# Point-cloud block: curve sorting, neighbour attention, normalisation, gated feed-forward

A Trainium2 kernel in raw Bass, and a series of changes to it. Each change is traced through the code, then its result is given.

The kernel ranks points along space-filling curves by pairwise comparisons, then runs four passes, two layers over two halves of the batch, of 43 steps with 12 points each, the last one padded. In every step Pool forms neighbour differences, PE makes scores, transposes, values and products in PSUM banks, ScalarE takes the exponentials and copies `atT` and `val` out of PSUM, and DVE does the softmax reductions and the final maximum. `pipeline` emits six direct steps, then `Fori` loops cut where spare work is inserted, then the tail, and `k` is the parity that selects one of two buffers. Each engine runs its own queue, and counting semaphores such as `v_sb`, `y_psum` and `ys_done`, raised once per step, order the engines against each other. `freed` waits until the consumer of an earlier step has released a buffer.

## The inputs

The reference program's inputs, by name, type and shape:

~~~text
x: float32 [8, 32, 512]
ctx_4096: float32 [8, 512, 512]
L0_xattn_W_lin1: float32 [64, 256]
L0_xattn_b_lin1: float32 [64]
L0_xattn_W_lin2: float32 [64, 256]
L0_xattn_b_lin2: float32 [64]
L0_xattn_W_conv1: float32 [32, 64]
L0_xattn_W_conv2: float32 [64, 64]
L0_xattn_W_conv3: float32 [32, 128]
L0_attn_bv_q: float32 [4, 128]
L0_attn_bv_k: float32 [4, 128]
L0_attn_bv_v: float32 [4, 128]
L0_ffn_w12: float32 [1024, 512]
L0_ffn_b12: float32 [1024]
L0_ffn_w3: float32 [512, 512]
L0_ffn_b3: float32 [512]
~~~

## The kernel

This version passes the check below. Parts that the changes do not touch are left out, as marked.

~~~python
from contextlib import ExitStack
from math import log, sqrt
import numpy as np
import concourse.bass as bass
from concourse import mybir
from concourse.alu_op_type import AluOpType as ALU
ACT = mybir.ActivationFunctionType
AX = mybir.AxisListType
F32 = mybir.dt.float32
F16 = mybir.dt.float16
BF16 = mybir.dt.bfloat16
I32 = mybir.dt.int32
B, C, N = 8, 32, 512
BH = 4
HALVES = B // BH
M = 4
K = 10
HEADS = 4
BITS = 10
NT = N // 128
EPS = 1e-5
G = 12
ROWS = G * K
SPAN = G + K - 1
COLS = HEADS * SPAN
STEPS = -(-N // G)
NPAD = STEPS * G
LEFT = K // 2
SW = 528
HEAD_SCALE = 1.0 / sqrt(32.0)
W_SCALE = 1024.0
PERMS = ([2, 0, 3, 1], [1, 3, 0, 2])
OUTS = (32, 64)
LAST_ROWS = (N - (STEPS - 1) * G) * K
def constants():
    def short(a):
        return (a.astype(np.float32).view(np.uint32) & np.uint32(0xFFFF0000)).view(np.float32)
# ... lines 38 to 52 left out
    return {
# ... lines 54 to 58 left out
        "c_iota": np.tile(np.arange(N, dtype=np.float16), (128, 1)),
        "c_causal": ((s // C == t // C) & (s <= t)).astype(np.float32),
        "c_rows3": np.stack([np.ones(B * N), -np.ones(B * N), np.tile(np.arange(N) % 256, B)]).astype(np.float32),
        "c_n": np.tile((q[:, None] % 16) * 32 + np.arange(32), (1, 2)).astype(np.int32),
    }
def build(nc, d):
    ctx = ExitStack()
    with ctx:
        def sb(name, shape, dt):
            return ctx.enter_context(nc.sbuf_tensor(name, shape, dt))
        def sem(name):
            return ctx.enter_context(nc.semaphore(name))
        bank = [ctx.enter_context(nc.psum_tensor(f"bank{i}", [128, 512], F32)) for i in range(8)]
        q_dram = nc.dram_tensor("q_scratch", (3, B * N), I32, kind="Internal").ap()
        chunk_dram = nc.dram_tensor("chunk_scratch", (4, 2, B * N), BF16, kind="Internal").ap()
        split_dram = nc.dram_tensor("split_scratch", (2, 2, B * N), F32, kind="Internal").ap()
# ... lines 75 to 90 left out
        X = sb("X", [128, HALVES, N], F32)
        FX = sb("FX", [128, HALVES, N], F32)
# ... lines 93 to 117 left out
        VW = HEADS * (SW - 3)
        SET = 2 * BH * HEADS * SW + 2 * BH * SW + 2 * BH * NPAD
        AREA = 2 * M * NT * N + 2 * SET + 4 * VW
        arena = sb("arena", [128, AREA], BF16)
        KN = 2 * B * N
        LA, RA, LB, RB = (arena[0:r, i * KN:(i + 1) * KN] for i, r in enumerate((6, 6, 4, 4)))
        def carver(v, at):
            def take(count, dt=F32):
                nonlocal at
                n = count * (2 if dt == F32 else 1)
                at += n
                return v[:, at - n:at].bitcast(dt)
            return take
# ... lines 131 to 146 left out
        def words(v):
            return v[:, 0:3 * 2 * 32].bitcast(I32).rearrange("p (w a j) -> p w a j", w=3, a=2)
# ... lines 149 to 169 left out
        xnT = take(4 * 256).rearrange("p (a n) -> p a n", a=4)
        gate = take(4 * 256).rearrange("p (a n) -> p a n", a=4)
        x4T = take(4 * 256).rearrange("p (a n) -> p a n", a=4)
        outb = take(2 * N).rearrange("p (a n) -> p a n", a=2)
        res = take(2 * N).rearrange("p (a n) -> p a n", a=2)
        alpha = sb("alpha", [128, 12], F32)
        def spread(v, n):
            return bass.AP(v.tensor, v.offset, list(v.ap) + [[0, n]])
        S = {name: sem(name) for name in (
            "coords x_in consts masks ones weights q_out q_in chunk_out chunk_in split_out split_in rows_in0 rows_in1 rows_in2 rows_in3 "
            "bind_in ffn_w frep0 frep1 stored "
            "coords_scaled chunks_done split_done own_psum own_ready cmp_ready act_counted low_ready dve_counted ranked "
            "folded fold_taken zeroed ident16_ready "
            "dve_link act_link pool_link "
            "f0_ready f1_ready f2_ready fT_psum fT_hi fT_lo onehot sorted_psum sorted_sb key_hi key_lo "
            "cen_done z_psum z_ready vT_psum vT_hi vT_lo "
            "x_main edge_done x_ready sc_ready mx_done d_ready e_ready sum_done r_ready a_ready aT_psum aT_sb "
            "v_psum v_sb y_psum ys_done ymax_done "
            "var_ready std_ready "
            "h3_psum x_updated att_in att_T att_Tc att_sc att_sg att_m att_o ffn_x ffn_T ffn_Tc "
            "ffn_h ffn_g ffn_x4 ffn_o out_ready").split()}
        block = ctx.enter_context(nc.Block())
        def chain(eng, name):
            count = [0]
            def link(ins):
                count[0] += 1
                ins.then_inc(S[name], 1)
                eng.wait_ge(S[name], count[0])
            return link
        PEEL = 6
        def pipeline(eng, step, lag, inserts):
            def insert(t):
                for work in inserts.get(t, ()):
                    work()
            for t in range(PEEL):
                step(t, t % 2)
                insert(t)
            end = STEPS - 1
            cuts = [PEEL] + [t + 1 for t in sorted(inserts) if PEEL <= t < end - 1] + [end]
            for lo, hi in zip(cuts, cuts[1:]):
                with eng.Fori(lo // 2, hi // 2) as i:
                    step(2 * i, 0)
                    step(2 * i + 1, 1)
                insert(hi - 1)
            for t in range(end, STEPS + lag):
                step(t, t % 2)
        def features_ready(eng, u, l):
            eng.wait_ge(S["f0_ready" if l == 0 else "f1_ready"], 1 if l == 0 else u + 1)
        def live(t):
            return not isinstance(t, int) or 0 <= t < STEPS
        def freed(eng, s, name, lag=2):
            if not isinstance(s, int) or s >= lag:
                eng.wait_ge(S[name], s + 1 - lag)
        def past(eng, q, name, each=1):
            if q >= 2:
                eng.wait_ge(S[name], each * STEPS * (q - 1))
        NWEIGHTS = 23
        PASSES = [(u, l) for l in range(2) for u in range(HALVES)]
        Z_BEFORE = [0, 1, 2, 4, 6]
        VC = 5
        VCW = VW // VC
        PREP = 11
        AFTER = 10
        def features(u, l):
            return FX[:, u, :] if l == 0 else F1[:, u, :]
        def spare_work(p, first, prepare, after):
            plan = dict(first)
            if p + 1 < len(PASSES):
                for j in range(PREP):
                    plan[7 + 2 * j] = [lambda j=j: prepare(p + 1, j)]
            else:
                for j in range(AFTER):
                    plan[7 + 2 * j] = [lambda j=j: after(0, j)]
            return plan
        def window(base, n0, step_list):
            v = base[:, bass.ds(n0, 1)]
            return bass.AP(v.tensor, v.offset, [v.ap[0]] + step_list)
        def by_head(v):
            return v.rearrange("p (b s h) -> p b h s", b=BH, h=HEADS)
        def heads(v):
            return v.rearrange("p (b h) -> p b h", b=BH)
        def spread(v, n):
            return bass.AP(v.tensor, v.offset, list(v.ap) + [[0, n]])
        def four(v):
            return v.rearrange("p (a n) -> p a n", a=4)
        SORT_BANK = (6, 7)
        VAL_BANK, Y_BANK = 4, 5
        @block.sync
        def _(sp):
            ctx4 = d["ctx_4096"]
            for c in range(3):
                sp.dma_start(crd[8 * c:8 * c + 8, :], ctx4[:, c, :]).then_inc(S["coords"], 16)
            for u in range(HALVES):
                sp.dma_start(X[:, u, :], d["x"][BH * u:BH * u + BH].rearrange("b c n -> (b c) n"))\
                    .then_inc(S["x_in"], 16)
            for dst, name in ((npoint, "c_n"), (ident, "c_ident"), (headmask, "c_headmask"), (iota, "c_iota")):
                sp.dma_start(dst[:, :], d[name]).then_inc(S["consts"], 16)
            sp.wait_ge(S["coords_scaled"], 1)
            sp.dma_start(q_dram.rearrange("c (b n) -> (c b) n", b=B), crq[:, :]).then_inc(S["q_out"], 16)
            sp.wait_ge(S["q_out"], 16)
            sp.dma_start(Q3[:, :, :], q_dram.rearrange("c (p j) -> p c j", j=32)).then_inc(S["q_in"], 16)
            sp.wait_ge(S["chunks_done"], 1)
            for j in range(4):
                sp.dma_start(chunk_dram[j].rearrange("m (p j) -> p m j", j=32),
                             chunks[:, j, :].rearrange("p (m j) -> p m j", m=2)).then_inc(S["chunk_out"], 16)
            sp.wait_ge(S["chunk_out"], 16 * 4)
            top = chunk_dram.rearrange("j m n -> j (m n)")
            for dst, src in ((LA[3:6, :], top[1:4, :]), (RA[0:3, :], top[1:4, :]),
                             (LB[2:3, :], top[0:1, :]), (RB[0:1, :], top[0:1, :])):
                sp.dma_start(dst, src).then_inc(S["chunk_in"], 16)
            sp.wait_ge(S["split_done"], 1)
            sp.dma_start(split_dram.rearrange("a m (p j) -> p a m j", j=32),
                         split.rearrange("p a (m j) -> p a m j", m=2)).then_inc(S["split_out"], 16)
            sp.wait_ge(S["split_out"], 16)
            flat = split_dram.rearrange("a m n -> a (m n)")
            sp.dma_start(split_rows, flat.rearrange("a (r p) -> r a p", p=128)).then_inc(S["split_in"], 16)
            for j in range(2 * B):
                if j >= 4:
                    sp.wait_ge(S["dve_counted"], j - 3)
                row = flat[:, N * j:N * j + N]
                sp.dma_start(key_rows[:, j % 4, :, :],
                             bass.AP(row.tensor, row.offset, [[0, 128], [2 * B * N, 2], [1, N]]))\
                    .then_inc(S[f"rows_in{j % 4}"], 16)
            for p, (u, l) in enumerate(PASSES):
                F = features(u, l)
                features_ready(sp, u, l)
                sp.wait_ge(S["zeroed"], 5)
                past(sp, p, "x_ready")
                for m in range(M):
                    for b in range(BH):
                        sp.dma_start(Frep[p % 2][C * m:C * m + C, b, 0:N], F[C * b:C * b + C, :])\
                            .then_inc(S[f"frep{p % 2}"], 16)
            sp.wait_ge(S["v_psum"], STEPS * 3)
            sp.wait_ge(S["x_ready"], STEPS * 3)
            for i, name in enumerate(("bv_q", "bv_k", "bv_v")):
                row = d[name].rearrange("h e -> (h e)")
                sp.dma_start(bind[:, i, :], bass.AP(row.tensor, row.offset, [[0, 128], [1, N]]))\
                    .then_inc(S["bind_in"], 16)
            b3 = d["b3"]
            sp.dma_start(b3row, bass.AP(b3.tensor, b3.offset, [[0, 128], [1, N]])).then_inc(S["bind_in"], 16)
            sp.dma_start(causal, d["c_causal"]).then_inc(S["bind_in"], 16)
            sp.dma_start(w12T, d["w12T"].rearrange("(k p) m -> p k m", p=128)).then_inc(S["ffn_w"], 16)
            sp.dma_start(w3T, d["w3T"].rearrange("(k p) m -> p k m", p=128)).then_inc(S["ffn_w"], 16)
            for u in range(HALVES):
                sp.wait_ge(S["out_ready"], u + 1)
                sp.dma_start(d["out"][BH * u:BH * u + BH].rearrange("b c n -> (b c) n"), outb[:, u, :])\
                    .then_inc(S["stored"], 16)
            sp.wait_ge(S["stored"], 16 * HALVES)
        @block.gpsimd
        def _(pool):
            g = nc.gpsimd
            for dst, r, k in ((LA[0:3], 0, 3), (RA[3:6], 1, 3), (LB[0:2], 0, 2), (RB[2:4], 1, 2), (LB[3:4], 2, 1),
                              (RB[1:2], 2, 1)):
                row = d["c_rows3"][r:r + 1, :]
                pool.dma_start(dst.rearrange("k (m n) -> k m n", m=2),
                               bass.AP(row.tensor, row.offset, [[0, k], [0, 2], [1, B * N]])).then_inc(S["ones"], 16)
            for dst, name in ((rows_ind, "c_rows"), (inner_mask, "c_inner"), (edge_mask, "c_edge")):
                pool.dma_start(dst[:, :], d[name]).then_inc(S["masks"], 16)
            for l in range(2):
                for r in range(128 // OUTS[l]):
                    pool.dma_start(wconvT[l][:, r * OUTS[l]:(r + 1) * OUTS[l]], d[f"wc{l}T"]).then_inc(S["weights"], 16)
                pool.dma_start(wlin[l], d[f"wl{l}"]).then_inc(S["weights"], 16)
                pool.dma_start(blin[l][:, :], d[f"bl{l}"].rearrange("(j a) -> j a", a=1)).then_inc(S["weights"], 16)
            g.memset(w3bd[:, :, :], 0.0).then_inc(S["pool_link"], 1)
            pool.wait_ge(S["pool_link"], 1)
            for b in range(BH):
                o = slice(C * b, C * b + C)
                r = 64 * (b % 2)
                for dst, src in ((w3bd[o, 0, o], d["w3cT"][0:C, :]), (w3bd[o, 1, o], d["w3cT"][C:2 * C, :]),
                                 (w3bd[r:r + 64, 2 + b // 2, o], d["w3cT"][2 * C:4 * C, :])):
                    pool.dma_start(dst, src).then_inc(S["weights"], 16)
            pool.dma_start(b12[:, :], d["b12"]).then_inc(S["weights"], 16)
            g.memset(z[:, :, :, N:NPAD], 0.0).then_inc(S["zeroed"], 1)
            pool.wait_ge(S["own_ready"], 1)
            def lower_differences(j, slot, half):
                pool.wait_ge(S[f"rows_in{slot}"], 16 * (j // 4) + 16)
                freed(pool, j, "dve_counted")
                for nt in range(NT):
                    g.tensor_scalar(low_dif[:, 4 * half + nt, :], key_rows[:, slot, 1, :], -1.0,
                                    own[:, 1, NT * j + nt:NT * j + nt + 1], ALU.mult, ALU.add)\
                        .then_inc(S["low_ready"], 1)
            for j in range(2 * B):
                lower_differences(j, j % 4, j % 2)
            pool.wait_ge(S["ranked"], 1)
            for k in range(2):
                g.memset(Sx[k][:, :, 0:LEFT], 0.0)
                g.memset(Sx[k][:, :, LEFT + N + 4:SW], 0.0).then_inc(S["zeroed"], 1)
                g.memset(Frep[k][:, :, N:NPAD], 0.0).then_inc(S["zeroed"], 1)
            for p, (u, l) in enumerate(PASSES):
                base = STEPS * p
                sx, fr = Sx[p % 2], Frep[p % 2]
                def form_x(t, k):
                    s = base + t
                    freed(pool, s, "sc_ready")
                    if isinstance(t, int) and t == 0:
                        pool.wait_ge(S[f"frep{p % 2}"], 16 * 16 * (p // 2 + 1))
                        pool.wait_ge(S["sorted_sb"], 2 * BH * (p + 1))
                    src = window(sx[:, 0, :], G * t, [[SW, BH], [1, G], [1, K]])
                    cen = window(fr[:, 0, :], G * t, [[NPAD, BH], [1, G], [0, K]])
                    out = xq[:, k, :].rearrange("p (b n i) -> p b n i", b=BH, n=G)
                    ins = g.tensor_tensor(out, src, cen, ALU.subtract)
                    if isinstance(t, int) and t == 0:
                        ins.then_inc(S["x_main"], 1)
                        pool.wait_ge(S["x_main"], p + 1)
                        for n in range(LEFT):
                            w = LEFT - n
                            ins = g.tensor_tensor(out[:, :, n, 0:w], window(sx[:, 0, :], n + K, [[SW, BH], [0, w]]),
                                                  window(fr[:, 0, :], n, [[NPAD, BH], [0, w]]), ALU.subtract)
                            if n < LEFT - 1:
                                ins.then_inc(S["edge_done"], 1)
                        pool.wait_ge(S["edge_done"], (LEFT - 1) * (p + 1))
                    ins.then_inc(S["x_ready"], 1)
                def normalise(t, k):
                    s = base + t
                    pool.wait_ge(S["r_ready"], s + 1)
                    freed(pool, s, "aT_psum")
                    g.tensor_tensor(by_head(at[0:ROWS, k, :]), by_head(ex[0:ROWS, k, :]),
                                    spread(heads(rs[0:ROWS, k, :]), SPAN), ALU.mult).then_inc(S["a_ready"], 1)
                form_x(0, 0)
                def step(t, k):
                    if not (isinstance(t, int) and t + 1 >= STEPS):
                        form_x(t + 1, 1 - k)
                    if live(t - 1):
                        normalise(t - 1, 1 - k)
                pipeline(pool, step, 1, {})
        @block.scalar
        def _(act):
            link = chain(act, "act_link")
            roots = [0]
            def root(n):
                roots[0] += 1
                act.wait_ge(S["var_ready"], roots[0])
                nc.scalar.activation(rstd[:, 0:n], mv[:, 0:n, 1], ACT.Sqrt, bias=eps_col[:, 0:1])\
                    .then_inc(S["std_ready"], 1)
            act.wait_ge(S["dve_link"], 3)
            root(2)
            act.wait_ge(S["consts"], 16 * 4)
            nc.scalar.copy(ident16[:, :], ident[:, :]).then_inc(S["ident16_ready"], 1)
            def count(j, i4):
                act.wait_ge(S["cmp_ready"], j + 1)
                for nt in range(NT):
                    ins = nc.scalar.activation(bank[i4 + nt][:, :], bank[i4 + nt][:, :], ACT.Sign,
                                               accum_out=counts[:, bass.ds(NT * j + nt, 1)])
                ins.then_inc(S["act_counted"], 1)
# ... lines 414 to 419 left out
            for l in range(2):
                O = OUTS[l]
# ... lines 422 to 432 left out
            def prepare(q, j):
                u, l = PASSES[q]
                par = q % 2
                def sorted_out(b):
# ... lines 437 to 442 left out
                    nc.scalar.copy(Sx[par][:, b, LEFT:LEFT + N], bank[SORT_BANK[b % 2]][:, :]).then_inc(S["sorted_sb"], 1)
                    act.wait_ge(S["sorted_sb"], n + 1)
                    nc.scalar.copy(Sx[par][:, b, LEFT + N:LEFT + N + 4],
                                   window(Sx[par][:, b, :], LEFT + N - 1, [[0, 4]])).then_inc(S["sorted_sb"], 1)
                    act.wait_ge(S["sorted_sb"], n + 2)
                    for h in range(HEADS):
                        ins = nc.scalar.activation(khi[par][:, b, h::HEADS], Sx[par][:, b, :], ACT.Copy,
                                                   scale=headmask[:, h:h + 1])
                    ins.then_inc(S["key_hi"], 1)
                def z_out(g):
                    act.wait_ge(S["z_psum"], Z_BEFORE[q] + g + 1)
                    past(act, q, "ys_done")
                    nc.scalar.activation(z[:, par, g, 0:N], bank[7][:, :], ACT.Identity, bias=bias[l][:, 0:1])\
                        .then_inc(S["z_ready"], 1)
                def values_high(c):
                    act.wait_ge(S["vT_psum"], VC * q + c + 1)
                    nc.scalar.copy(vT[:, par, 0, VCW * c:VCW * c + VCW], bank[6 + c % 2][:, 0:VCW])\
                        .then_inc(S["vT_hi"], 1)
# ... lines 461 to 467 left out
                elif j == 1:
                    act.wait_ge(S["fT_psum"], q + 1)
                    if q:
                        act.wait_ge(S["sorted_psum"], BH * q)
                    nc.scalar.copy(fT[:, 0, :], bank[6][:, :]).then_inc(S["fT_hi"], 1)
                elif j == 2:
                    z_out(0)
# ... lines 475 to 499 left out
            for p, (u, l) in enumerate(PASSES):
                O = OUTS[l]
                base = STEPS * p
                def step(t, k):
                    s = base + t
                    if live(t):
                        act.wait_ge(S["d_ready"], s + 1)
                        freed(act, s, "a_ready")
                        nc.scalar.activation(ex[0:ROWS, k, :], dif[0:ROWS, k, :], ACT.Exp,
                                             scale=HEAD_SCALE).then_inc(S["e_ready"], 1)
                    if live(t - 2):
                        act.wait_ge(S["aT_psum"], s - 1)
                        freed(act, s - 2, "y_psum")
                        nc.scalar.copy(atT[:, k, :], bank[2 + k][0:COLS, 0:BH * ROWS]).then_inc(S["aT_sb"], 1)
                        act.wait_ge(S["v_psum"], s - 1)
                        nc.scalar.activation(val[:, k, 0:BH * O], bank[VAL_BANK][0:COLS, 0:BH * O],
                                             ACT.Copy, scale=1.0 / W_SCALE).then_inc(S["v_sb"], 1)
                first = {1: [lambda p=p: root(PASSES[p - 1][1] + 1)]} if p else {}
                pipeline(act, step, 2, spare_work(p, first, prepare, after))
            root(2)
            for j in range(AFTER):
                after(1, j)
            for m in range(4):
                act.wait_ge(S["ffn_h"], m + 1)
                nc.scalar.activation(gate[:, m, :], bank[m][:, 0:256], ACT.Silu, bias=b12[:, m:m + 1]).then_inc(S["ffn_g"], 1)
        @block.tensor
        def _(pe):
            pe.wait_ge(S["chunk_in"], 16 * 4)
            pe.wait_ge(S["ones"], 16 * 6)
            def cols(v, start, n):
                return v[:, bass.ds(start, n)]
            def compare(j, i4):
                freed(pe, j, "act_counted")
                a = N * j
                for nt in range(NT):
                    o = bank[i4 + nt][:, :]
                    nc.tensor.matmul(o, cols(LA, a + 128 * nt, 128), cols(RA, a, N), start=True, stop=False)
                    ins = nc.tensor.matmul(o, cols(LB, a + 128 * nt, 128), cols(RB, a, N), start=False, stop=True)
                ins.then_inc(S["cmp_ready"], 1)
# ... lines 539 to 543 left out
            pe.wait_ge(S["act_counted"], 2 * B)
            pe.wait_ge(S["consts"], 16 * 4)
            pe.wait_ge(S["split_in"], 16)
            for a in range(2):
                ins = nc.tensor.transpose(bank[0][:, 64 * a:64 * a + 64], split_rows[:, a, :], ident[0:64, 0:64])
            ins.then_inc(S["own_psum"], 1)
            pe.wait_ge(S["own_ready"], 1)
            pe.wait_ge(S["weights"], 16 * NWEIGHTS)
            pe.wait_ge(S["masks"], 16 * 3)
            for l in range(2):
                O = OUTS[l]
# ... lines 555 to 571 left out
            def prepare(q, j):
                u, l = PASSES[q]
                par = q % 2
                F = features(u, l)
                def sort(b):
                    pe.wait_ge(S["onehot"], BH * q + b + 1)
                    if b >= 2:
                        pe.wait_ge(S["sorted_sb"], 2 * (BH * q + b - 2) + 1)
                    for nt in range(NT):
                        for part in range(2):
                            for m in range(M):
                                ins = nc.tensor.matmul(bank[SORT_BANK[b % 2]][C * m:C * m + C, :],
                                                       fT[:, part, 128 * nt + C * b:128 * nt + C * b + C],
                                                       perm[:, b % 2, m * NT + nt, :],
                                                       start=(nt == 0 and part == 0), stop=(nt == NT - 1 and part == 1))
                    ins.then_inc(S["sorted_psum"], 1)
                def centre(g):
                    w = slice(128 * g, 128 * g + 128)
                    nc.tensor.matmul(bank[7][:, :], wcen[l][:, w], cen32[:, :], start=True, stop=False)
                    nc.tensor.matmul(bank[7][:, :], wdif[l][:, w], F, start=False, stop=True).then_inc(S["z_psum"], 1)
                def value_columns(c):
                    n = VC * q + c
                    if c >= 2:
                        pe.wait_ge(S["vT_hi"], n - 1)
                        pe.wait_ge(S["vT_lo"], n - 1)
                    for i, (w, keys) in enumerate(((wv_hi, khi), (wv_lo, khi), (wv_hi, klo))):
                        for b in range(BH):
                            ins = nc.tensor.matmul(bank[6 + c % 2][C * b:C * b + C, 0:VCW], w[l][:, :],
                                                   keys[par][:, b, VCW * c:VCW * c + VCW], start=(i == 0), stop=(i == 2))
                    ins.then_inc(S["vT_psum"], 1)
# ... lines 602 to 633 left out
            def after(u, j):
                if j == 0:
                    pe.wait_ge(S["f2_ready"], u + 1)
                    if u == 0:
                        pe.wait_ge(S["sorted_sb"], 2 * BH * len(PASSES))
                    else:
                        pe.wait_ge(S["ffn_Tc"], 1)
# ... lines 641 to 671 left out
            for p, (u, l) in enumerate(PASSES):
                O = OUTS[l]
                base = STEPS * p
                par = p % 2
                pe.wait_ge(S["key_hi"], BH * (p + 1))
                pe.wait_ge(S["key_lo"], BH * (p + 1))
                if l == 0:
                    pe.wait_ge(S["vT_hi"], VC * (p + 1))
# ... lines 680 to 696 left out
                def turn(t, k):
                    s = base + t
                    pe.wait_ge(S["a_ready"], s + 1)
                    freed(pe, s, "aT_sb")
                    for b in range(BH):
                        ins = nc.tensor.transpose(bank[2 + k][0:COLS, ROWS * b:ROWS * b + ROWS],
                                                  at[0:ROWS, k, COLS * b:COLS * b + COLS], ident[0:ROWS, 0:ROWS])
                    ins.then_inc(S["aT_psum"], 1)
                def values(t, k):
                    s = base + t
                    freed(pe, s, "v_sb", 1)
                    o = bank[VAL_BANK][0:COLS, 0:BH * O]
                    if l == 0:
                        for a in range(2):
                            ins = nc.tensor.matmul(o, cols(vT[:, par, a, :], HEADS * G * t, COLS), ident16[:, :],
                                                   start=(a == 0), stop=(a == 1))
                    else:
                        for b in range(BH):
                            hi, lo = (cols(keys[:, b, :], HEADS * G * t, COLS) for keys in (khi[par], klo[par]))
                            for i, (w, keys) in enumerate(((wv_hi, hi), (wv_lo, hi), (wv_hi, lo))):
                                ins = nc.tensor.matmul(o[:, O * b:O * b + O], keys, w[l][:, :],
                                                       start=(i == 0), stop=(i == 2))
                    ins.then_inc(S["v_psum"], 1)
                def products(t, k):
                    s = base + t
                    pe.wait_ge(S["aT_sb"], s + 1)
                    pe.wait_ge(S["v_sb"], s + 1)
                    freed(pe, s, "ys_done", 1)
                    for b in range(BH):
                        r, c = (C * b, 0) if l == 0 else (64 * (b % 2), ROWS * (b // 2))
                        ins = nc.tensor.matmul(bank[Y_BANK][r:r + O, c:c + ROWS], val[:, k, O * b:O * b + O],
                                               atT[:, k, ROWS * b:ROWS * b + ROWS], start=True, stop=True,
                                               skip_group_check=True)
                    ins.then_inc(S["y_psum"], 1)
                def step(t, k):
                    if live(t):
                        scores(t, k)
                    if live(t - 2):
                        turn(t - 2, k)
                        values(t - 2, k)
                    if live(t - 3):
                        products(t - 3, 1 - k)
# ... lines 739 to 741 left out
            pe.wait_ge(S["ffn_Tc"], 2)
            pe.wait_ge(S["ffn_w"], 32)
            pe.wait_ge(S["ymax_done"], STEPS * len(PASSES))
            for m in range(4):
# ... lines 746 to 758 left out
        def _(dve):
# ... lines 760 to 766 left out
            def to_root(ins):
                variances[0] += 1
                ins.then_inc(S["var_ready"], 1)
            def inverse_root(n):
                dve.wait_ge(S["std_ready"], variances[0])
                link(v.reciprocal(rstd[:, 0:n], rstd[:, 0:n]))
            c1 = lambda i: cs[:, i:i + 1]
            dve.wait_ge(S["coords"], 48)
            link(v.tensor_reduce(c1(0), crd, AX.X, ALU.min))
            link(v.tensor_reduce(c1(1), crd, AX.X, ALU.max))
# ... lines 777 to 799 left out
            v.tensor_scalar(crq, crf, 0.0, top, ALU.max, ALU.min).then_inc(S["coords_scaled"], 1)
            dve.wait_ge(S["x_in"], 32)
            for u in range(HALVES):
                link(v.bn_stats(bst[:, u, 0, :], X[:, u, :]))
# ... lines 804 to 806 left out
            for u in range(HALVES):
                ins = v.tensor_scalar(FX[:, u, :], X[:, u, :], mv[:, u, 0:1], rstd[:, u:u + 1], ALU.subtract, ALU.mult)
            ins.then_inc(S["f0_ready"], 1)
            SHL, SHR, SAR = ALU.logical_shift_left, ALU.logical_shift_right, ALU.arith_shift_right
            AND, OR, XOR = ALU.bitwise_and, ALU.bitwise_or, ALU.bitwise_xor
            dve.wait_ge(S["q_in"], 16)
            for a, order in ((0, (0, 1, 2)), (1, (1, 0, 2))):
                for w in range(3):
# ... lines 815 to 818 left out
            def join(X3):
                x3, s1 = (T.rearrange("p w a j -> p (w a j)") for T in (X3, T1))
                for sh, keep in ((16, 0x030000FF), (8, 0x0300F00F), (4, 0x030C30C3), (2, 0x09249249)):
                    link(v.scalar_tensor_tensor(s1, x3, sh, x3, SHL, OR))
                    link(v.tensor_scalar(x3, s1, keep, None, AND))
                word = [X3[:, w, :, :].rearrange("p a j -> p (a j)") for w in range(3)]
                k1 = T1[:, 0, :, :].rearrange("p a j -> p (a j)")
                link(v.scalar_tensor_tensor(k1, word[0], 1, word[1], SHL, OR))
                link(v.scalar_tensor_tensor(key, k1, 1, word[2], SHL, OR))
            join(XK)
            dve.wait_ge(S["consts"], 16 * 4)
            link(v.tensor_scalar(T3[:, 0, :], key, 127, 1, AND, SHL))
            link(v.tensor_scalar(T3[:, 1, :], npoint[:, :], 8, None, SHR))
# ... lines 832 to 838 left out
            H = [XH[:, w, :, :].rearrange("p a j -> p (a j)") for w in range(3)]
# ... lines 840 to 857 left out
            for w in range(3):
                ins = v.tensor_tensor(H[w], H[w], t2, XOR)
            link(ins)
            join(XH)
            link(v.tensor_scalar(T3[:, 0, :], key, 6, None, SHR))
            link(v.tensor_scalar(T3[:, 1, :], key, 63, 9, AND, SHL))
            link(v.tensor_tensor(T3[:, 2, :], T3[:, 1, :], npoint[:, :], OR))
            v.tensor_scalar(split[:, 0, :], T3[:, 0, :], float(2 ** 15), None, ALU.mult)
            v.tensor_copy(split[:, 1, :], T3[:, 2, :]).then_inc(S["split_done"], 1)
            def count(round4, slot, half):
                j = 4 * round4 + slot
                dve.wait_ge(S[f"rows_in{slot}"], 16 * round4 + 16)
                for nt in range(NT):
                    dve.wait_ge(S["low_ready"], NT * j + nt + 1)
                    ins = v.scalar_tensor_tensor(low_dif[:, 4 * half + nt, :], key_rows[:, slot, 0, :],
                                                 own[:, 0, bass.ds(NT * j + nt, 1)], low_dif[:, 4 * half + nt, :],
                                                 ALU.subtract, ALU.is_lt,
                                                 accum_out=ranks[:, bass.ds(2 * B * NT + NT * j + nt, 1)])
                ins.then_inc(S["dve_counted"], 1)
            for r in range(4):
                count(0, r, r % 2)
            with dve.Fori(1, B // 2) as i:
                for r in range(4):
                    count(i, r, r % 2)
            dve.wait_ge(S["act_counted"], 2 * B)
            dve.wait_ge(S["dve_counted"], 2 * B)
            v.tensor_scalar(ranks[:, 0:2 * B * NT], counts[:, :], -0.5, 0.5 * (N - 1), ALU.mult, ALU.add)\
                .then_inc(S["ranked"], 1)
            dve.wait_ge(S["ranked"], 1)
            for l in range(2):
                dve.wait_ge(S["fold_taken"], 3 * l + 1)
                v.tensor_tensor(wv_lo[l][:, :], wfull[l], wback[l], ALU.subtract).then_inc(S["fold_taken"], 1)
            def prepare(q, j):
                u, l = PASSES[q]
                par = q % 2
                def one_hot(b):
                    if q or b >= 2:
                        dve.wait_ge(S["sorted_psum"], BH * q + b - 1)
                    for m in range(M):
                        for nt in range(NT):
                            r = (m * B + BH * u + b) * NT + nt
                            ins = v.tensor_scalar(perm[:, b % 2, m * NT + nt, :], iota[:, :],
                                                  ranks[:, r:r + 1], None, ALU.is_equal)
                    ins.then_inc(S["onehot"], 1)
                def keys_low(b):
                    dve.wait_ge(S["key_hi"], BH * q + b + 1)
                    for h in range(HEADS):
                        ins = v.scalar_tensor_tensor(klo[par][:, b, h::HEADS], Sx[par][:, b, :], headmask[:, h:h + 1],
                                                     khi[par][:, b, h::HEADS], ALU.mult, ALU.subtract)
                    ins.then_inc(S["key_lo"], 1)
                if j == 0:
                    one_hot(0)
                elif j == 1:
                    dve.wait_ge(S["fT_hi"], q + 1)
                    v.tensor_tensor(fT[:, 1, :], bank[6][:, :], fT[:, 0, :], ALU.subtract).then_inc(S["fT_lo"], 1)
                    one_hot(1)
                elif 3 <= j <= 6:
# ... lines 915 to 923 left out
            def finish(p):
                u, l = PASSES[p]
                inverse_root(l + 1)
                for g in range(l + 1):
                    link(v.tensor_scalar(ymax[:, g, 0:N], ymax[:, g, 0:N], mv[:, g, 0:1], rstd[:, g:g + 1],
                                         ALU.subtract, ALU.mult))
                    dst = F1[:, u, :] if l == 0 else F2[:, g, :]
                    ins = v.scalar_tensor_tensor(dst, ymax[:, g, 0:N], 0.2, ymax[:, g, 0:N], ALU.mult, ALU.max)
                ins.then_inc(S["f1_ready" if l == 0 else "f2_ready"], 1)
            def stats(src):
                link(v.bn_stats(lst[:, :], src))
                to_root(v.bn_aggr(mv[:, 0, :], lst[:, :]))
            def after(u, j):
                x = X[:, u, :]
                if j == 0 and u == 0:
                    dve.wait_ge(S["bind_in"], 16 * 5)
                    wb, sgn = (a.rearrange("p a (h e) -> p (a h) e", h=4) for a in (bind, sgb))
                    link(v.tensor_reduce(alpha[:, :], wb, AX.X, ALU.add, apply_absolute_value=True))
# ... lines 942 to 977 left out
            for p, (u, l) in enumerate(PASSES):
                base = STEPS * p
                par = p % 2
                def softmax_in(t, k):
                    s = base + t
                    sc = by_head(bank[k][0:ROWS, 0:BH * COLS])
                    dve.wait_ge(S["sc_ready"], s + 1)
                    v.tensor_reduce(heads(mx[0:ROWS, k, :]), sc, AX.X, ALU.max).then_inc(S["mx_done"], 1)
                    dve.wait_ge(S["mx_done"], s + 1)
                    freed(dve, s, "e_ready")
                    v.tensor_tensor(by_head(dif[0:ROWS, k, :]), sc,
                                    spread(heads(mx[0:ROWS, k, :]), SPAN), ALU.subtract).then_inc(S["d_ready"], 1)
                def softmax_sum(t, k):
                    s = base + t
                    dve.wait_ge(S["e_ready"], s + 1)
                    v.tensor_reduce(heads(sm[0:ROWS, k, :]), by_head(ex[0:ROWS, k, :]),
                                    AX.X, ALU.add).then_inc(S["sum_done"], 1)
                    dve.wait_ge(S["sum_done"], s + 1)
                    freed(dve, s, "a_ready")
                    v.reciprocal(rs[0:ROWS, k, :], sm[0:ROWS, k, :]).then_inc(S["r_ready"], 1)
                def outputs(t, k):
                    s = base + t
                    w = ROWS * (l + 1)
                    dve.wait_ge(S["y_psum"], s + 1)
                    if isinstance(t, int) and t == 0:
                        dve.wait_ge(S["z_ready"], Z_BEFORE[p + 1])
                    freed(dve, s, "ymax_done")
                    def by_point(a):
                        return a.rearrange("p (g n i) -> p g n i", g=l + 1, n=G)
                    v.tensor_tensor(by_point(ys[:, k, 0:w]), by_point(bank[Y_BANK][:, 0:w]),
                                    window(z[:, par, 0, :], G * t, [[NPAD, l + 1], [1, G], [0, K]]), ALU.add)\
                        .then_inc(S["ys_done"], 1)
                    dve.wait_ge(S["ys_done"], s + 1)
                    real = LAST_ROWS if isinstance(t, int) and t == STEPS - 1 else ROWS
                    for g in range(l + 1):
                        v.bn_stats(bst[:, g, bass.ds(t, 1), :], ys[:, k, ROWS * g:ROWS * g + real])
                    v.tensor_reduce(ymax[:, 0:l + 1, bass.ds(G * t, G)], by_point(ys[:, k, 0:w]),
                                    AX.X, ALU.max).then_inc(S["ymax_done"], 1)
                def step(t, k):
                    if live(t):
                        softmax_in(t, k)
                    if live(t - 1):
                        softmax_sum(t - 1, 1 - k)
                    if live(t - 4):
                        outputs(t - 4, k)
# ... lines 1023 to 1039 left out
def kernel(**inputs):
# ... lines 1041 to 1056 left out
    d = {k[3:]: nc.dram_tensor(k, a.shape, mybir.dt.from_np(a.dtype), kind="ExternalInput").ap()
         for k, a in arrays.items()}
    d["out"] = nc.dram_tensor("out", (B, C, N), F32, kind="ExternalOutput").ap()
# ... lines 1060 to 1063 left out
~~~

## The check

Each version is built for the chip and then run in the instruction-level simulator with its race detector on. The run must end, and the outputs must be finite and agree with the reference within bounds. A version can fail by a data race (a PSUM bank conflict among them), a semaphore race, a deadlock, NaN or inf, wrong values, a read of memory that it has not written, or a refusal by the build. The simulator fills memory that was never written with NaN and refuses most reads of bytes that still belong to an earlier tile.

## Change 1, to the kernel above

~~~diff
--- before.py
+++ after.py
@@ -704,8 +704,8 @@
                     ins.then_inc(S["aT_psum"], 1)
                 def values(t, k):
                     s = base + t
-                    freed(pe, s, "v_sb", 1)
-                    o = bank[VAL_BANK][0:COLS, 0:BH * O]
+                    freed(pe, s, "v_sb")
+                    o = bank[VAL_BANK][0:COLS, 256 * k:256 * k + BH * O]
                     if l == 0:
                         for a in range(2):
                             ins = nc.tensor.matmul(o, cols(vT[:, par, a, :], HEADS * G * t, COLS), ident16[:, :],
~~~

In `values`, the output in `bank[VAL_BANK]` moves to the half starting at column `256 * k`, and the wait on `v_sb` goes from one step back to two. Two things are to be checked: whether the looser wait keeps PE's writes off columns and a bank that ScalarE is still reading, and whether ScalarE's copy into `val` reads the columns that `values` wrote for that step.

`values` of step `s` now waits for `v_sb` >= `s` - 1, and for `s` = 1 `freed` emits no wait. The copy of step 0 into `val` is what raises `v_sb` to 1. PE first waits for that count in `products` of step 0, and `step` places `products(t - 3, 1 - k)` after `values(t - 2, k)`. `turn` of step 1 waits for `a_ready` >= 2, which rests on ScalarE's `Exp` of step 1, issued before the copy of step 0.

ScalarE's copy of step 0 waits for `v_psum` >= 1, which `values` of step 0 raises, so it can read bank 4, columns 0 to 127, while PE writes columns 256 to 383 for step 1. Both use partitions 0 to 83. The Trainium skill's page "PSUM — Partial Sum Buffer" makes bank and quadrant the unit that must be guarded, so separate columns give no protection.

ScalarE still reads `bank[VAL_BANK][0:COLS, 0:BH * O]` at odd steps, where `values` wrote from column 256. That second fault begins with the copy of step 1, after the unordered pair.

Verdict: it fails with a data race.

Result: the version failed with a data race.

~~~text
PsumBankConflict: PSUM bank conflict (core 0): PE WRITE(bank4) and the earlier Activation READ(bank4) both use PSUM bank 4, partitions 0-31, and nothing orders them: the earlier instruction is Activation instruction #129 and engine PE is only synchronized with Activation instructions through #126. Two engines may not access one 2048-byte PSUM bank within the same 32-partition quadrant at the same time, reads included and whether or not their bytes overlap (here partitions 0-83 on Activation and 0-83 on PE): the bank is one single-ported RAM per partition and the hardware does not arbitrate. On trn2 the NEFF runs to completion and NRT reports TRAINIUM_NC_ERROR_TYPE_PSUM_COLLISION (NRT_EXEC_COMPLETED_WITH_ERR, code 1004), a colliding read can return corrupted data and a colliding Activation or DVE write is mostly dropped; measured for every pairing of a PE write, an Activation read or write and a DVE read or write in one block, clean across quadrants and across banks. Order the two with a semaphore wait, or put them on different banks. (neuron-cc's scheduler fences such pairs, in a pass concourse does not run; Tile serializes the accesses to each PSUM bank.)
[cut]
~~~

## Change 2, to the kernel above

~~~diff
--- before.py
+++ after.py
@@ -176,8 +176,8 @@
         def spread(v, n):
             return bass.AP(v.tensor, v.offset, list(v.ap) + [[0, n]])
         S = {name: sem(name) for name in (
-            "coords x_in consts masks ones weights q_out q_in chunk_out chunk_in split_out split_in rows_in0 rows_in1 rows_in2 rows_in3 "
-            "bind_in ffn_w frep0 frep1 stored "
+            "coords x_in consts masks ones weights q_out q_in chunk_out chunk_in split_out split_in rows_in "
+            "bind_in ffn_w frep stored "
             "coords_scaled chunks_done split_done own_psum own_ready cmp_ready act_counted low_ready dve_counted ranked "
             "folded fold_taken zeroed ident16_ready "
             "dve_link act_link pool_link "
@@ -289,7 +289,7 @@
                 row = flat[:, N * j:N * j + N]
                 sp.dma_start(key_rows[:, j % 4, :, :],
                              bass.AP(row.tensor, row.offset, [[0, 128], [2 * B * N, 2], [1, N]]))\
-                    .then_inc(S[f"rows_in{j % 4}"], 16)
+                    .then_inc(S["rows_in"], 16)
             for p, (u, l) in enumerate(PASSES):
                 F = features(u, l)
                 features_ready(sp, u, l)
@@ -298,7 +298,7 @@
                 for m in range(M):
                     for b in range(BH):
                         sp.dma_start(Frep[p % 2][C * m:C * m + C, b, 0:N], F[C * b:C * b + C, :])\
-                            .then_inc(S[f"frep{p % 2}"], 16)
+                            .then_inc(S["frep"], 16)
             sp.wait_ge(S["v_psum"], STEPS * 3)
             sp.wait_ge(S["x_ready"], STEPS * 3)
             for i, name in enumerate(("bv_q", "bv_k", "bv_v")):
@@ -342,7 +342,7 @@
             g.memset(z[:, :, :, N:NPAD], 0.0).then_inc(S["zeroed"], 1)
             pool.wait_ge(S["own_ready"], 1)
             def lower_differences(j, slot, half):
-                pool.wait_ge(S[f"rows_in{slot}"], 16 * (j // 4) + 16)
+                pool.wait_ge(S["rows_in"], 16 * j + 16)
                 freed(pool, j, "dve_counted")
                 for nt in range(NT):
                     g.tensor_scalar(low_dif[:, 4 * half + nt, :], key_rows[:, slot, 1, :], -1.0,
@@ -362,7 +362,7 @@
                     s = base + t
                     freed(pool, s, "sc_ready")
                     if isinstance(t, int) and t == 0:
-                        pool.wait_ge(S[f"frep{p % 2}"], 16 * 16 * (p // 2 + 1))
+                        pool.wait_ge(S["frep"], 16 * 16 * (p + 1))
                         pool.wait_ge(S["sorted_sb"], 2 * BH * (p + 1))
                     src = window(sx[:, 0, :], G * t, [[SW, BH], [1, G], [1, K]])
                     cen = window(fr[:, 0, :], G * t, [[NPAD, BH], [1, G], [0, K]])
@@ -512,7 +512,7 @@
                         freed(act, s - 2, "y_psum")
                         nc.scalar.copy(atT[:, k, :], bank[2 + k][0:COLS, 0:BH * ROWS]).then_inc(S["aT_sb"], 1)
                         act.wait_ge(S["v_psum"], s - 1)
-                        nc.scalar.activation(val[:, k, 0:BH * O], bank[VAL_BANK][0:COLS, 0:BH * O],
+                        nc.scalar.activation(val[:, k, 0:BH * O], bank[VAL_BANK][0:COLS, 256 * k:256 * k + BH * O],
                                              ACT.Copy, scale=1.0 / W_SCALE).then_inc(S["v_sb"], 1)
                 first = {1: [lambda p=p: root(PASSES[p - 1][1] + 1)]} if p else {}
                 pipeline(act, step, 2, spare_work(p, first, prepare, after))
@@ -704,8 +704,8 @@
                     ins.then_inc(S["aT_psum"], 1)
                 def values(t, k):
                     s = base + t
-                    freed(pe, s, "v_sb", 1)
-                    o = bank[VAL_BANK][0:COLS, 0:BH * O]
+                    freed(pe, s, "v_sb")
+                    o = bank[VAL_BANK][0:COLS, 256 * k:256 * k + BH * O]
                     if l == 0:
                         for a in range(2):
                             ins = nc.tensor.matmul(o, cols(vT[:, par, a, :], HEADS * G * t, COLS), ident16[:, :],
@@ -721,9 +721,10 @@
                     s = base + t
                     pe.wait_ge(S["aT_sb"], s + 1)
                     pe.wait_ge(S["v_sb"], s + 1)
-                    freed(pe, s, "ys_done", 1)
+                    freed(pe, s, "ys_done")
                     for b in range(BH):
                         r, c = (C * b, 0) if l == 0 else (64 * (b % 2), ROWS * (b // 2))
+                        c += 256 * k
                         ins = nc.tensor.matmul(bank[Y_BANK][r:r + O, c:c + ROWS], val[:, k, O * b:O * b + O],
                                                atT[:, k, ROWS * b:ROWS * b + ROWS], start=True, stop=True,
                                                skip_group_check=True)
@@ -864,9 +865,8 @@
             link(v.tensor_tensor(T3[:, 2, :], T3[:, 1, :], npoint[:, :], OR))
             v.tensor_scalar(split[:, 0, :], T3[:, 0, :], float(2 ** 15), None, ALU.mult)
             v.tensor_copy(split[:, 1, :], T3[:, 2, :]).then_inc(S["split_done"], 1)
-            def count(round4, slot, half):
-                j = 4 * round4 + slot
-                dve.wait_ge(S[f"rows_in{slot}"], 16 * round4 + 16)
+            def count(j, slot, half):
+                dve.wait_ge(S["rows_in"], 16 * j + 16)
                 for nt in range(NT):
                     dve.wait_ge(S["low_ready"], NT * j + nt + 1)
                     ins = v.scalar_tensor_tensor(low_dif[:, 4 * half + nt, :], key_rows[:, slot, 0, :],
@@ -875,10 +875,10 @@
                                                  accum_out=ranks[:, bass.ds(2 * B * NT + NT * j + nt, 1)])
                 ins.then_inc(S["dve_counted"], 1)
             for r in range(4):
-                count(0, r, r % 2)
+                count(r, r, r % 2)
             with dve.Fori(1, B // 2) as i:
                 for r in range(4):
-                    count(i, r, r % 2)
+                    count(4 * i + r, r, r % 2)
             dve.wait_ge(S["act_counted"], 2 * B)
             dve.wait_ge(S["dve_counted"], 2 * B)
             v.tensor_scalar(ranks[:, 0:2 * B * NT], counts[:, :], -0.5, 0.5 * (N - 1), ALU.mult, ALU.add)\
@@ -1004,7 +1004,7 @@
                     freed(dve, s, "ymax_done")
                     def by_point(a):
                         return a.rearrange("p (g n i) -> p g n i", g=l + 1, n=G)
-                    v.tensor_tensor(by_point(ys[:, k, 0:w]), by_point(bank[Y_BANK][:, 0:w]),
+                    v.tensor_tensor(by_point(ys[:, k, 0:w]), by_point(bank[Y_BANK][:, 256 * k:256 * k + w]),
                                     window(z[:, par, 0, :], G * t, [[NPAD, l + 1], [1, G], [0, K]]), ALU.add)\
                         .then_inc(S["ys_done"], 1)
                     dve.wait_ge(S["ys_done"], s + 1)
~~~

The change merges `rows_in0` to `rows_in3` into `rows_in` and `frep0` and `frep1` into `frep`, and alternates column halves of `VAL_BANK` and `Y_BANK` under two-step waits. Two things are to be checked: whether each half is read where it was written and not overwritten early, and whether each count awaited on `rows_in` or `frep` implies that the transfers it stands for have landed.

`products` and `outputs` both use `256 * k`, and `values` and the copy into `val` do so as well, each with `k` the parity of its own step. `products` of step `s` + 2 waits for `ys_done` >= `s` + 1, and `values` likewise for `v_sb`, so within a pass no half is overwritten early. Adjacent steps still share one bank without an order between PE and its reader, a second fault that lies in the passes.

SP issues the loads for `j` = 0 to 3 with no wait between them, since `if j >= 4` guards the one wait in that loop. All four now add 16 to `rows_in`, 64 in total. The Trainium skill's page "DMA: Bandwidth & Descriptors" says that engines post their increments separately and that DMAs sharing a semaphore can fill each other's counts. DVE's wait for 16 in `count(0, 0, 0)` can therefore pass on increments of later loads while slot 0 of `key_rows` is incomplete. Pool's wait behind `low_ready` has the same value and the same gap.

`frep` mixes passes 0 and 1 likewise. Ranking precedes every pass, so `rows_in` is met first.

Verdict: it fails with a semaphore race.

Result: the version failed with a semaphore race.

~~~text
SemaphoreRace: DVE (I-8918) waits for semaphore $112 rows_in >= 16, which can be met by SP (I-79) (incremented it to 16) and also by SP (I-82) (incremented it to 64): on hardware the wait may pass after either.
~~~

## Change 3, to the kernel above

~~~diff
--- before.py
+++ after.py
@@ -181,7 +181,7 @@
             "coords_scaled chunks_done split_done own_psum own_ready cmp_ready act_counted low_ready dve_counted ranked "
             "folded fold_taken zeroed ident16_ready "
             "dve_link act_link pool_link "
-            "f0_ready f1_ready f2_ready fT_psum fT_hi fT_lo onehot sorted_psum sorted_sb key_hi key_lo "
+            "f0_ready f1_ready f2_ready fT_psum fT_hi fT_lo onehot sorted_psum sorted_sb sorted_low key_hi key_lo "
             "cen_done z_psum z_ready vT_psum vT_hi vT_lo "
             "x_main edge_done x_ready sc_ready mx_done d_ready e_ready sum_done r_ready a_ready aT_psum aT_sb "
             "v_psum v_sb y_psum ys_done ymax_done "
@@ -207,9 +207,13 @@
             end = STEPS - 1
             cuts = [PEEL] + [t + 1 for t in sorted(inserts) if PEEL <= t < end - 1] + [end]
             for lo, hi in zip(cuts, cuts[1:]):
-                with eng.Fori(lo // 2, hi // 2) as i:
-                    step(2 * i, 0)
-                    step(2 * i + 1, 1)
+                if hi - lo == 2:
+                    step(lo, 0)
+                    step(lo + 1, 1)
+                else:
+                    with eng.Fori(lo // 2, hi // 2) as i:
+                        step(2 * i, 0)
+                        step(2 * i + 1, 1)
                 insert(hi - 1)
             for t in range(end, STEPS + lag):
                 step(t, t % 2)
@@ -224,6 +228,7 @@
             if q >= 2:
                 eng.wait_ge(S[name], each * STEPS * (q - 1))
         NWEIGHTS = 23
+        OWN_AT = 10
         PASSES = [(u, l) for l in range(2) for u in range(HALVES)]
         Z_BEFORE = [0, 1, 2, 4, 6]
         VC = 5
~~~

In `pipeline`, a loop range of exactly two steps is emitted as two direct `step` calls instead of a `Fori`, and the semaphore `sorted_low` and the constant `OWN_AT` are added. Two things are to be checked: whether `step` given the integers `lo` and `lo + 1` issues the same work, buffer parity and waits as the loop, and whether `sorted_low` can be allocated without anything depending on it.

`spare_work` places inserts at 7, 9, up to 27, or up to 25 in the last pass, so `cuts` begins 6, 8, 10 and ends with 42. The ranges of two steps each ran as one trip of `Fori`, where `2 * i` equals `lo`. Every `lo` is even, so `step(lo, 0)` and `step(lo + 1, 1)` keep the parity, and `insert(hi - 1)` still follows.

The steps receive integers from 6 to 27. `live` is true for them and for offsets down to `t - 4`, which is at least 2. In `freed` the argument `s` is at least 2, so a lag of 1 or 2 emits the same wait as the non-integer branch. The special cases `t == 0` and `t == STEPS - 1`, which is 42, stay untouched. `bass.ds` already takes integers in the six peeled steps. Pool has no inserts and keeps its loop from 6 to 42.

`sorted_low` makes 92 names in `S`, under the 256 semaphores on the core, of which some are reserved. The kernel above has no such key, and the diff adds no wait or increment on it. `OWN_AT` is only assigned.

Verdict: it passes the check.

Result: the version passed the check.
